# A change to a kernel

A Trainium2 kernel in Tile. Each change is traced through the code before it is run; then its result is given, and at the end why.

## The inputs

The reference program's inputs, by name, type and shape:

~~~text
L0_attn_a_x: float32 [2, 1024, 512]
L0_attn_a_w_in: float32 [2560, 512]
L0_attn_a_w_out: float32 [512, 512]
L0_attn_b_Wq1: float32 [512, 512]
L0_attn_b_Wq2: float32 [512, 512]
L0_attn_b_Wk: float32 [512, 512]
L0_attn_b_Wv: float32 [512, 512]
L0_attn_b_Wlam: float32 [512, 16]
L0_attn_b_Wo: float32 [512, 512]
L0_ffn_w_gate_up: float32 [4096, 512]
L0_ffn_w_proj: float32 [512, 2048]
~~~

## The kernel

This version passes the check below.

~~~python
import math
from contextlib import ExitStack
import concourse.bass as bass
import concourse.tile as tile
from concourse import mybir
from concourse.bass import ts
from concourse.masks import make_identity
from concourse._compat import with_exitstack
F32 = mybir.dt.float32
F32R = mybir.dt.float32r
BF = mybir.dt.bfloat16
AF = mybir.ActivationFunctionType
ALU = mybir.AluOpType
AX = mybir.AxisListType
P = 128
D = 512
NKC = D // P
NT = 2048
NTT = NT // P
SEQ = 1024
BLK = 512
TPB = BLK // P
NBLK = NT // BLK
HD = 32
CHUNK = 64
CPB = BLK // CHUNK
FF = 2048
NF = FF // P
LN_EPS = 1e-5
RMS_EPS = 1.1920928955078125e-07
A_MIN, A_MAX = 0.6, 0.9995
PREFIX_MIN = 1e-6
TERNARY_CUT = 0.501953125
SCALE_MIN = 1e-8
MASKED = -1e30
@with_exitstack
def kernel_body(
    ctx: ExitStack,
    tc: tile.TileContext,
    x: bass.AP,
    w_in_t: bass.AP,
    w_out_t: bass.AP,
    wq1: bass.AP,
    wq2: bass.AP,
    wk: bass.AP,
    wv: bass.AP,
    wlam: bass.AP,
    wo: bass.AP,
    w_gu: bass.AP,
    w_pt: bass.AP,
    out: bass.AP,
):
    nc = tc.nc
    const = ctx.enter_context(tc.tile_pool(name="const", bufs=1))
    xpool = ctx.enter_context(tc.tile_pool(name="xres", bufs=1))
    ps_pools = []
    def open_psum(s, name):
        ps_pools.append((
            s.enter_context(tc.tile_pool(name=f"ps_big_{name}", bufs=2, space=bass.MemoryType.PSUM)),
            s.enter_context(tc.tile_pool(name=f"ps_bank_{name}", bufs=4, space=bass.MemoryType.PSUM)),
        ))
    def big(name):
        return ps_pools[-1][0].tile([P, 2, BLK], F32, tag="big", name=name)
    def bank(name):
        return ps_pools[-1][1].tile([P, BLK], F32, tag="bank", name=name)
    xres = [xpool.tile([P, D], F32, tag=f"x{i}", name=f"x{i}") for i in range(NTT)]
    def load_x(lo, hi):
        for i in range(lo, hi):
            nc.sync.dma_start(out=xres[i], in_=x[ts(i, P), :])
    load_x(0, TPB)
    ident = const.tile([P, P], F32, name="ident")
    make_identity(nc, ident)
    ident16 = const.tile([P, P], BF, name="ident16")
    make_identity(nc, ident16)
    groupmean = const.tile([P, P], BF, name="groupmean")
    nc.vector.memset(groupmean, 0.0)
    for i in range(2):
        nc.vector.memset(groupmean[ts(i, 64), ts(i, 64)], 1.0 / 64)
    ffmean = const.tile([P, 1], F32, name="ffmean")
    nc.vector.memset(ffmean, 1.0 / FF)
    two = const.tile([P, 1], F32, name="two")
    nc.vector.memset(two, 2.0)
    ln_eps = const.tile([P, 1], F32, name="ln_eps")
    nc.vector.memset(ln_eps, LN_EPS)
    rms_eps = const.tile([P, 1], F32, name="rms_eps")
    nc.vector.memset(rms_eps, RMS_EPS)
    def layernorm_stats(pool, tiles, name):
        n = len(tiles)
        mv = pool.tile([P, n, 2], F32, tag="ln_mv", name=f"mv_{name}")
        for j, i in enumerate(tiles):
            st = pool.tile([P, 6], F32, tag="ln_st", name=f"st_{name}_{j}")
            nc.vector.bn_stats(st, xres[i])
            nc.vector.bn_aggr(mv[:, j, :], st)
        rstd = pool.tile([P, n], F32, tag="ln_rstd", name=f"rstd_{name}")
        nc.scalar.activation(rstd, mv[:, :, 1], AF.Sqrt, bias=ln_eps)
        nc.vector.reciprocal(rstd, rstd)
        return mv, rstd
    def normal_transposed(pool, i, j, mv, rstd, name, psum=bank):
        xn = pool.tile([P, D], F32, tag="xn", name=f"xn_{name}")
        nc.vector.tensor_scalar(
            xn, xres[i], mv[:, j, 0:1], rstd[:, j : j + 1], ALU.subtract, ALU.mult
        )
        pt = psum(f"xnt_{name}")
        for c in range(NKC):
            nc.tensor.transpose(pt[:, ts(c, P)], xn[:, ts(c, P)], ident)
        return pt.rearrange("p (c t) -> p c t", c=NKC)
    kept = ctx.enter_context(tc.tile_pool(name="kept", bufs=1, space=bass.MemoryType.DRAM))
    w_kept = [kept.tile([P, 3, D], F32R, tag=f"wk{f}", name=f"w_kept{f}") for f in range(NF)]
    def ternary_chunk(pool, f):
        w32 = pool.tile([P, 3, D], F32, tag="w32", name=f"w32_{f}")
        for e, src in enumerate((
            w_gu[f].rearrange("p c n -> p (c n)"),
            w_gu[NF + f].rearrange("p c n -> p (c n)"),
            w_pt[ts(f, P), :],
        )):
            nc.sync.dma_start(out=w32[:, e, :], in_=src)
        mag = pool.tile([P, 3, D], BF, tag="mag", name=f"mag{f}")
        nc.scalar.activation(mag, w32, AF.Abs)
        sign = pool.tile([P, 3, D], BF, tag="sign", name=f"sign{f}")
        nc.scalar.sign(sign, w32)
        scale = pool.tile([P, 3, D], BF, tag="scale", name=f"scale{f}")
        for e in range(3):
            pm = bank(f"pm{f}_{e}")
            nc.tensor.matmul(pm, groupmean, mag[:, e, :], start=True, stop=True)
            nc.scalar.copy(scale[:, e, :], pm)
        nc.vector.tensor_scalar(scale, scale, SCALE_MIN, None, ALU.max)
        one = pool.tile([P, 3, D], BF, tag="one", name=f"one{f}", bufs=1)
        nc.vector.scalar_tensor_tensor(one, scale, TERNARY_CUT, mag, ALU.mult, ALU.is_lt)
        nc.vector.tensor_sub(scale, scale, mag)
        nc.vector.tensor_add(scale, scale, mag)
        nc.vector.tensor_mul(scale, scale, one)
        nc.vector.tensor_mul(scale, scale, sign)
        w = pool.tile([P, 3, D], F32R, tag="w", name=f"w_made{f}", bufs=1)
        nc.scalar.copy(w, scale)
        nc.sync.dma_start(out=w_kept[f].bitcast(F32), in_=w.bitcast(F32))
    with ExitStack() as s:
        open_psum(s, "a")
        wa = s.enter_context(tc.tile_pool(name="wa", bufs=1))
        ap_ = s.enter_context(tc.tile_pool(name="a_act", bufs=2))
        tp = s.enter_context(tc.tile_pool(name="ternary", bufs=2))
        w_sec = []
        for i in range(5):
            w = wa.tile([P, NKC, D], F32, tag=f"w_in{i}", name=f"w_in{i}")
            nc.sync.dma_start(
                out=w, in_=w_in_t[:, ts(i, D)].rearrange("(c p) n -> p c n", p=P)
            )
            w_sec.append(w)
        w_q, w_k, w_v, w_a, w_g = w_sec
        load_x(TPB, 2 * TPB)
        w_out = wa.tile([P, NKC, D], F32, name="w_out")
        nc.sync.dma_start(out=w_out, in_=w_out_t.rearrange("(c p) n -> p c n", p=P))
        load_x(2 * TPB, NTT)
        headmean = wa.tile([P, NKC, 16], F32, name="headmean")
        nc.gpsimd.memset(headmean, 1.0 / HD)
        for base, sign in ((0, 1), (HD - 1, -1)):
            nc.gpsimd.affine_select(
                out=headmean, in_=headmean, compare_op=ALU.is_ge, fill=0.0, base=base,
                pattern=[[sign * P, NKC], [-sign * HD, 16]], channel_multiplier=sign,
            )
        headrow = wa.tile([16, NKC, P], F32, name="headrow")
        nc.gpsimd.memset(headrow, 1.0)
        for base, sign in ((0, 1), (HD - 1, -1)):
            nc.gpsimd.affine_select(
                out=headrow, in_=headrow, compare_op=ALU.is_ge, fill=0.0, base=base,
                pattern=[[sign * P, NKC], [sign, P]], channel_multiplier=-sign * HD,
            )
        goes_on = wa.tile([P, BLK], F32, name="goes_on")
        nc.gpsimd.memset(goes_on, 1.0)
        nc.gpsimd.memset(goes_on[:, 0:BLK:CHUNK], 0.0)
        a_start = []
        for i in range(2):
            z = wa.tile([P, BLK], F32, name=f"a_start{i}")
            nc.gpsimd.memset(z, 0.0)
            a_start.append(z)
        def a_input(t):
            tiles = range(t * TPB, (t + 1) * TPB)
            mv, rstd = layernorm_stats(ap_, tiles, f"a{t}")
            xt = ap_.tile([P, NKC, BLK], F32, tag="xt", name=f"a_xt{t}")
            for j, i in enumerate(tiles):
                pt = normal_transposed(ap_, i, j, mv, rstd, f"a{i}")
                nc.scalar.copy(xt[:, :, ts(j, P)], pt)
            return xt
        def project(po, w, c, xt):
            for k in range(NKC):
                nc.tensor.matmul(
                    po, w[:, k, ts(c, P)], xt[:, k, :], start=(k == 0), stop=(k == NKC - 1)
                )
        quantised = [range(0, 1), range(1, 6), range(6, 11), range(11, NF)]
        before = [None] * NKC
        xt = a_input(0)
        for t in range(NBLK):
            q = ap_.tile([P, NKC, BLK], F32, tag="q", name=f"q{t}", bufs=1)
            pss = bank(f"pss{t}")
            for c in range(NKC):
                pq = bank(f"pq{t}_{c}")
                project(pq, w_q, c, xt)
                nc.scalar.copy(q[:, c, :], pq)
                sq = ap_.tile([P, BLK], F32, tag="sq", name=f"sq{t}_{c}")
                nc.scalar.square(sq, pq)
                nc.tensor.matmul(
                    pss[:16, :], headmean[:, c, :], sq, start=(c == 0), stop=(c == NKC - 1)
                )
            rq = ap_.tile([16, BLK], F32, tag="rq", name=f"rq{t}")
            nc.scalar.activation(rq, pss[:16, :], AF.Sqrt, bias=rms_eps[:16])
            nc.vector.reciprocal(rq, rq)
            for f in quantised[t]:
                ternary_chunk(tp, f)
            yt = ap_.tile([P, NKC, BLK], F32, tag="yt", name=f"yt{t}", bufs=1)
            for c in range(NKC):
                n = f"{t}_{c}"
                kv, ag = big(f"kv{n}"), big(f"ag{n}")
                project(kv[:, 0, :], w_k, c, xt)
                project(kv[:, 1, :], w_v, c, xt)
                project(ag[:, 0, :], w_a, c, xt)
                project(ag[:, 1, :], w_g, c, xt)
                u = ap_.tile([P, BLK], F32, tag="u", name=f"u{n}")
                nc.scalar.activation(u, kv[:, 0, :], AF.Tanh)
                v = ap_.tile([P, BLK], F32, tag="v", name=f"v{n}")
                nc.scalar.copy(v, kv[:, 1, :])
                a = ap_.tile([P, BLK], F32, tag="a", name=f"a{n}")
                nc.scalar.activation(a, ag[:, 0, :], AF.Sigmoid, bias=two)
                gate = ap_.tile([P, BLK], F32, tag="gate", name=f"gate{n}")
                nc.scalar.activation(gate, ag[:, 1, :], AF.Sigmoid)
                nc.gpsimd.tensor_mul(u, u, v)
                nc.vector.tensor_scalar(a, a, A_MIN, A_MAX, ALU.max, ALU.min)
                start = a_start[c % 2]
                nc.vector.tensor_copy(start[:, 0:BLK:CHUNK], a[:, 0:BLK:CHUNK])
                nc.vector.memset(a[:, 0:BLK:CHUNK], 0.0)
                prefix = ap_.tile([P, BLK], F32, tag="prefix", name=f"prefix{n}")
                nc.vector.tensor_tensor_scan(prefix, a, start, 0.0, ALU.mult, ALU.add)
                inv = ap_.tile([P, BLK], F32, tag="inv", name=f"inv{n}")
                nc.vector.tensor_scalar(inv, prefix, PREFIX_MIN, None, ALU.max)
                nc.vector.reciprocal(inv, inv)
                nc.gpsimd.tensor_mul(u, u, inv)
                acc = ap_.tile([P, BLK], F32, tag="acc", name=f"acc{n}")
                nc.vector.tensor_tensor_scan(acc, goes_on, u, 0.0, ALU.mult, ALU.add)
                state = ap_.tile([P, CPB + 1], F32, tag=f"state{c}", name=f"state{n}")
                if t % (SEQ // BLK) == 0:
                    nc.vector.memset(state[:, 0:1], 0.0)
                else:
                    nc.vector.tensor_copy(state[:, 0:1], before[c][:, CPB : CPB + 1])
                nc.vector.tensor_tensor_scan(
                    state[:, 1 : CPB + 1],
                    acc[:, CHUNK - 1 : BLK : CHUNK],
                    prefix[:, CHUNK - 1 : BLK : CHUNK],
                    state[:, 0:1],
                    ALU.add,
                    ALU.mult,
                )
                before[c] = state
                nc.vector.tensor_tensor(
                    acc.rearrange("p (n i) -> p n i", i=CHUNK),
                    acc.rearrange("p (n i) -> p n i", i=CHUNK),
                    state[:, 0:CPB].unsqueeze(2).to_broadcast([P, CPB, CHUNK]),
                    ALU.add,
                )
                nc.gpsimd.tensor_mul(acc, acc, prefix)
                pr = bank(f"pr{n}")
                nc.tensor.matmul(pr, headrow[:, c, :], rq, start=True, stop=True)
                qn = ap_.tile([P, BLK], F32, tag="qn", name=f"qn{n}")
                nc.vector.tensor_mul(qn, pr, q[:, c, :])
                nc.vector.tensor_mul(acc, acc, qn)
                nc.gpsimd.tensor_sub(acc, acc, v)
                nc.vector.tensor_mul(acc, acc, gate)
                nc.gpsimd.tensor_add(yt[:, c, :], acc, v)
            if t + 1 < NBLK:
                xt = a_input(t + 1)
            for j in range(TPB):
                po = bank(f"a_out{t}_{j}")
                for k in range(NKC):
                    nc.tensor.matmul(
                        po, yt[:, k, ts(j, P)], w_out[:, k, :],
                        start=(k == 0), stop=(k == NKC - 1),
                    )
                xi = xres[t * TPB + j]
                nc.vector.tensor_add(xi, xi, po)
    rings = []
    def ring(name):
        return rings[-1].tile([P, BLK], F32, tag="ring", name=name)
    def feed_forward(which, store):
        with ExitStack() as s:
            wqp = s.enter_context(tc.tile_pool(name=f"wq{which}", bufs=1))
            ws = [wqp.tile([P, 3, D], F32R, tag=f"w{f}", name=f"w{which}_{f}") for f in range(NF)]
            fp = s.enter_context(tc.tile_pool(name=f"ff{which}", bufs=2))
            rings.append(
                s.enter_context(
                    tc.tile_pool(name=f"ff_ring{which}", bufs=4, space=bass.MemoryType.PSUM)
                )
            )
            ps_out = s.enter_context(
                tc.tile_pool(name=f"ff_out{which}", bufs=1, space=bass.MemoryType.PSUM)
            )
            def ff_input(t):
                tiles = range(t * TPB, (t + 1) * TPB)
                mv, rstd = layernorm_stats(fp, tiles, f"f{which}_{t}")
                xs = fp.tile([P, 2, NKC, BLK], F32R, tag="xs", name=f"xs{which}_{t}")
                for j, i in enumerate(tiles):
                    n = f"f{which}_{i}"
                    pt = normal_transposed(fp, i, j, mv, rstd, n, ring)
                    hi, lo = (xs[:, e, :, ts(j, P)] for e in range(2))
                    nc.scalar.copy(hi, pt)
                    nc.vector.tensor_sub(lo, pt, hi.bitcast(F32))
                return xs
            def gate_up(t, f, xs, ssq):
                n = f"{which}_{t}_{f}"
                pg, pu = ring(f"g{n}"), ring(f"u{n}")
                for part, po in enumerate((pg, pu)):
                    for k in range(NKC):
                        for e in range(2):
                            nc.tensor.matmul(
                                po, ws[f][:, part, ts(k, P)], xs[:, e, k, :],
                                start=(k == 0 and e == 0), stop=(k == NKC - 1 and e == 1),
                            )
                h = fp.tile([P, BLK], F32, tag="h", name=f"h{n}")
                nc.scalar.activation(h, pg, AF.Silu)
                nc.vector.tensor_mul(h, h, pu)
                hp = fp.tile([P, 2, BLK], F32R, tag="hs", name=f"hs{n}", bufs=3)
                nc.scalar.copy(hp[:, 0, :], h)
                nc.vector.tensor_sub(hp[:, 1, :], h, hp[:, 0, :].bitcast(F32))
                if f == 0:
                    nc.scalar.square(ssq, h)
                else:
                    sq = fp.tile([P, BLK], F32, tag="sq", name=f"sq{n}")
                    nc.scalar.square(sq, h)
                    nc.gpsimd.tensor_add(ssq, ssq, sq)
                return hp
            def down(f, hp, po):
                for j in range(TPB):
                    for e in range(2):
                        nc.tensor.matmul(
                            po[j], hp[:, e, ts(j, P)], ws[f][:, 2, :],
                            start=(f == 0 and e == 0), stop=(f == NF - 1 and e == 1),
                        )
            def finish_block(t, ssq, po):
                pm = ring(f"msq{which}_{t}")
                for j in range(TPB):
                    nc.tensor.matmul(
                        pm[:, j : j + 1], ssq[:, ts(j, P)], ffmean, start=True, stop=True
                    )
                inv = fp.tile([P, TPB], F32, tag="inv", name=f"inv{which}_{t}")
                nc.scalar.activation(inv, pm[:, :TPB], AF.Sqrt, bias=rms_eps)
                nc.vector.reciprocal(inv, inv)
                for j in range(TPB):
                    i = t * TPB + j
                    nc.vector.scalar_tensor_tensor(
                        xres[i], po[j], inv[:, j : j + 1], xres[i], ALU.mult, ALU.add
                    )
                    if store:
                        nc.sync.dma_start(out=out[ts(i, P), :], in_=xres[i])
            for f in range(NF):
                nc.sync.dma_start(out=ws[f].bitcast(F32), in_=w_kept[f].bitcast(F32))
            xs = ff_input(0)
            waiting = []
            def down_one():
                t, f, hp, po, ssq = waiting.pop(0)
                down(f, hp, po)
                if f == NF - 1:
                    finish_block(t, ssq, po)
            for t in range(NBLK):
                ssq = fp.tile([P, BLK], F32, tag="ssq", name=f"ssq{which}_{t}")
                po = [
                    ps_out.tile([P, BLK], F32, tag=f"out{j}", name=f"f_out{which}_{t}_{j}")
                    for j in range(TPB)
                ]
                for f in range(NF):
                    hp = gate_up(t, f, xs, ssq)
                    if waiting:
                        down_one()
                    waiting.append((t, f, hp, po, ssq))
                    if f == NF // 2 and t + 1 < NBLK:
                        xs_next = ff_input(t + 1)
                xs = xs_next
            while waiting:
                down_one()
            rings.pop()
    feed_forward(0, False)
    NQ = SEQ // P
    NG = 4
    NH = 16
    QB = BLK // P
    HV = HD + 1
    with ExitStack() as s:
        b1 = s.enter_context(tc.tile_pool(name="b_one", bufs=1))
        b2 = s.enter_context(tc.tile_pool(name="b_two", bufs=2))
        ps_ring = s.enter_context(
            tc.tile_pool(name="b_ring", bufs=7, space=bass.MemoryType.PSUM)
        )
        ps_y = s.enter_context(tc.tile_pool(name="b_y", bufs=1, space=bass.MemoryType.PSUM))
        kd = s.enter_context(tc.tile_pool(name="b_dram", bufs=2, space=bass.MemoryType.DRAM))
        def ring_bank(name, dtype=F32):
            return ps_ring.tile(
                [P, BLK if dtype == F32 else 2 * BLK], dtype, tag="ring", name=name
            )
        causal = b1.tile([P, P], F32, name="causal")
        nc.gpsimd.memset(causal, 0.0)
        nc.gpsimd.affine_select(
            out=causal, in_=causal, compare_op=ALU.is_ge, fill=MASKED, base=0,
            pattern=[[-1, P]], channel_multiplier=1,
        )
        ones = b1.tile([P, P], BF, name="ones")
        nc.gpsimd.memset(ones, 1.0)
        head_of = b1.tile([32 + NH, NKC, P], F32, name="head_of")
        nc.gpsimd.memset(head_of, 0.0)
        for base in (0, 32):
            nc.gpsimd.affine_select(
                out=head_of, in_=head_of, compare_op=ALU.not_equal, fill=1.0, base=base,
                pattern=[[8, 2], [1, 2], [2, 4], [0, HD]], channel_multiplier=-1,
            )
        rows_of = [slice(0, NH), slice(32, 32 + NH)]
        maxima = []
        for i in range(4):
            m = b1.tile([P, QB, P], BF, name=f"maxima{i}")
            nc.gpsimd.memset(m, 0.0)
            maxima.append(m)
        w_l = b1.tile([P, NKC, NH], F32, name="w_l")
        nc.sync.dma_start(out=w_l, in_=wlam.rearrange("(c p) n -> p c n", p=P))
        val = b1.tile([P, NQ, NH + 1, HV], F32, name="val")
        nc.gpsimd.memset(val[:, :, :, HD:HV], 1.0)
        nc.gpsimd.memset(val[:, :, NH, 0:HD], 0.0)
        pairs = [
            (b, g, p, par)
            for b in range(NT // SEQ) for g in range(NG) for p in range(2) for par in range(2)
        ]
        stats, xts, scratch, stacks, nmax, lams, totals, shares = {}, {}, {}, {}, {}, {}, {}, {}
        def load_weights(b, g):
            w = b2.tile([P, NKC, D], F32, tag="w", name=f"w_qk{b}_{g}")
            src = wq1 if g < 2 else wq2
            nc.sync.dma_start(
                out=w[:, :, 0:256],
                in_=src[:, ts(g % 2, 256)].rearrange("(c p) n -> p c n", p=P),
            )
            nc.sync.dma_start(
                out=w[:, :, 256:384], in_=wk[:, ts(g, P)].rearrange("(c p) n -> p c n", p=P)
            )
            return w
        def normal_stats(b):
            stats[b] = layernorm_stats(b2, range(b * NQ, (b + 1) * NQ), f"b{b}")
            xts[b] = b1.tile([P, NKC, SEQ], F32, tag="xt", name=f"b_xt{b}")
        def normalise(b, j):
            i = b * NQ + j
            pt = normal_transposed(b2, i, j, *stats[b], f"b{i}", ring_bank)
            nc.scalar.copy(xts[b][:, :, ts(j, P)], pt)
        def values(b, w_v):
            xt = xts[b]
            for j in range(NQ):
                pv = ring_bank(f"pv{b}_{j}")
                for k in range(NKC):
                    nc.tensor.matmul(
                        pv, xt[:, k, ts(j, P)], w_v[:, k, :], start=(k == 0), stop=(k == NKC - 1)
                    )
                nc.vector.tensor_copy(
                    val[:, j, 0:NH, 0:HD], pv.rearrange("p (h d) -> p h d", d=HD)
                )
        def load_values(b):
            w_v = b2.tile([P, NKC, D], F32, tag="w", name=f"w_v{b}")
            nc.sync.dma_start(out=w_v, in_=wv.rearrange("(c p) n -> p c n", p=P))
            return w_v
        def lambdas(b):
            lam = b1.tile([32 + NH, SEQ], F32, tag="lam", name=f"lam{b}")
            for e in range(2):
                po = ring_bank(f"pl{b}_{e}")
                for k in range(NKC):
                    nc.tensor.matmul(
                        po[rows_of[1]], w_l[:, k, :], xts[b][:, k, ts(e, BLK)],
                        start=(k == 0), stop=(k == NKC - 1),
                    )
                nc.scalar.activation(lam[rows_of[1], ts(e, BLK)], po[rows_of[1]], AF.Sigmoid)
            lams[b] = lam
        def project(b, g, kind, e, w):
            n = f"{b}_{g}_{kind}"
            po = ring_bank(f"pq{n}_{e}")
            for k in range(NKC):
                nc.tensor.matmul(
                    po, w[:, k, ts(kind, P)], xts[b][:, k, ts(e, BLK)],
                    start=(k == 0), stop=(k == NKC - 1),
                )
            parts = b2.tile([P, 2, BLK], F32R, tag="parts", name=f"parts{n}_{e}")
            hi, lo = parts[:, 0, :], parts[:, 1, :]
            if kind == 2:
                nc.scalar.copy(hi, po)
                nc.vector.tensor_sub(lo, po, hi.bitcast(F32))
            else:
                scale = 1.0 / math.sqrt(HD)
                nc.scalar.mul(hi, po, scale)
                nc.vector.scalar_tensor_tensor(
                    lo, po, scale, hi.bitcast(F32), ALU.mult, ALU.subtract
                )
            if e == 0:
                scratch[b, g, kind] = kd.tile([4, 2, HD, SEQ], F32, tag=f"sc{kind}", name=f"sc{n}")
            sc = scratch[b, g, kind]
            for r in range(2):
                for i in range(4):
                    nc.sync.dma_start(
                        out=sc[i, r, :, ts(e, BLK)], in_=parts[ts(i, HD), r, :].bitcast(F32)
                    )
        def load_stack(b, g, kind, i):
            n = f"{b}_{g}_{kind}_{i}"
            sc = scratch[b, g, kind]
            if kind == 2:
                st = b2.tile([P, SEQ], F32R, tag="ks", name=f"ks{n}", bufs=4)
                for r in range(4):
                    nc.sync.dma_start(out=st[ts(r, HD)].bitcast(F32), in_=sc[i, r // 2])
            else:
                st = b2.tile([P, SEQ], F32R, tag="qs", name=f"qs{n}", bufs=6)
                for r in range(2):
                    nc.sync.dma_start(
                        out=st[ts(r, 2 * HD)].bitcast(F32),
                        in_=sc[i].rearrange("e d n -> (e d) n"),
                    )
            stacks[b, g, kind, i] = st
        def load_stacks(pair):
            b, g, p, par = pair
            for e in range(2):
                if par == 0:
                    load_stack(b, g, 2, 2 * p + e)
                load_stack(b, g, par, 2 * p + e)
        def operands(pair, e):
            b, g, p, par = pair
            i = 2 * p + e
            return stacks[b, g, 2, i], stacks[b, g, par, i], 4 * g + i
        def name(pair):
            return "_".join(map(str, pair))
        max_banks = [
            [(0, 0, 128, (0, 1)), (1, 0, 256, (0, 1)), (2, 0, 384, (0,)), (2, 0, 384, (1,))],
            [(j, 0, 512, (e,)) for j in (3, 4) for e in range(2)],
            [(4, 512, 128, (0, 1)), (5, 0, 512, (0,)), (5, 0, 512, (1,))],
            [(5, 512, 256, (0, 1)), (6, 0, 512, (0,)), (6, 0, 512, (1,))],
            [(6, 512, 384, (0,)), (6, 512, 384, (1,)), (7, 0, 512, (0,))],
            [(7, 0, 512, (1,)), (7, 512, 512, (0,)), (7, 512, 512, (1,))],
        ]
        def maxima_step(pair, step):
            if step == 0:
                nmax[pair] = b2.tile([P, 2, NQ, 2], F32, tag="nmax", name=f"nmax{name(pair)}")
            for i, (j, first, nk, heads) in enumerate(max_banks[step]):
                po = ring_bank(f"s{name(pair)}_{step}_{i}")[:, : len(heads) * nk]
                po = po.rearrange("p (e n) -> p e n", n=nk)
                for x, e in enumerate(heads):
                    ks, qs, _ = operands(pair, e)
                    nc.tensor.matmul(
                        po[:, x, :], qs[:, ts(j, P)], ks[:, first : first + nk],
                        start=True, stop=True,
                    )
                if first + nk == (j + 1) * P:
                    diagonal = po[:, :, nk - P :]
                    nc.vector.tensor_tensor(
                        diagonal, diagonal,
                        causal.unsqueeze(1).to_broadcast([P, len(heads), P]), ALU.add,
                    )
                nc.vector.tensor_reduce(
                    nmax[pair][:, first // BLK, j, heads[0] : heads[-1] + 1], po,
                    AX.X, ALU.max, negate=True,
                )
        turned = {}
        n_maxima = [0]
        def split_maxima(pair, half):
            m = maxima[n_maxima[0] % 4]
            n_maxima[0] += 1
            src = nmax[pair][:, 0, ts(half, QB), :]
            if half:
                nc.vector.tensor_tensor(src, src, nmax[pair][:, 1, ts(half, QB), :], ALU.min)
            part = m.rearrange("p j (d e r) -> p j d e r", d=2, e=2)
            rest = b2.tile([P, QB, 2], F32, tag="mrest", name=f"mrest{name(pair)}_{half}")
            nc.gpsimd.tensor_copy(part[:, :, 0, :, 0], src)
            nc.gpsimd.tensor_sub(rest, src, part[:, :, 0, :, 0])
            nc.gpsimd.tensor_copy(part[:, :, 0, :, 1], rest)
            nc.gpsimd.tensor_sub(part[:, :, 0, :, 2], rest, part[:, :, 0, :, 1])
            nc.gpsimd.tensor_copy(part[:, :, 1, :, 0:3], part[:, :, 0, :, 0:3])
            turned[pair, half] = m
        def turn_maxima(pair, half):
            m = turned[pair, half]
            po = ring_bank(f"mt{name(pair)}_{half}", BF)[:, 0:BLK]
            for j in range(QB):
                nc.tensor.transpose(po[:, ts(j, P)], m[:, j, :], ident16)
            mt = b2.tile([P, BLK], BF, tag="mt", name=f"mt_s{name(pair)}_{half}", bufs=4)
            nc.vector.tensor_copy(mt, po)
            turned[pair, half] = mt
        units = [(qb, kb) for qb in range(2) for kb in range((qb + 1) * QB)]
        outs = {}
        def weights_step(pair, step):
            made, banks = [], {}
            for u in (2 * step, 2 * step + 1):
                qb, kb = units[u]
                lo = max(0, kb - qb * QB) * P
                made.append((u, kb, lo, BLK - lo, kb >= qb * QB))
            for u, kb, lo, nq, _ in made:
                for e in range(2):
                    ks, qs, _ = operands(pair, e)
                    banks[u, e] = ring_bank(f"t{name(pair)}_{u}_{e}")
                    q0 = (qb + 1) * BLK - nq
                    nc.tensor.matmul(
                        banks[u, e][:, :nq], ks[:, ts(kb, P)], qs[:, q0 : q0 + nq],
                        start=True, stop=False,
                    )
            for i, (u, kb, lo, nq, _) in enumerate(made):
                for e in range(2):
                    rows = slice(64 * i + 32 * e, 64 * i + 32 * e + 3)
                    nc.tensor.matmul(
                        banks[u, e][:, :nq], ones[rows], turned[pair, qb][rows, lo:],
                        start=False, stop=True,
                    )
            steps = []
            for u, kb, lo, nq, diagonal in made:
                pr = b2.tile([P, 2, BLK], F32, tag="pr", name=f"pr{name(pair)}_{u}", bufs=4)
                for e in range(2):
                    nc.scalar.activation(pr[:, e, :nq], banks[u, e][:, :nq], AF.Exp)
                if diagonal:
                    nc.gpsimd.affine_select(
                        out=pr[:, :, :P], in_=pr[:, :, :P], compare_op=ALU.is_ge, fill=0.0,
                        base=0, pattern=[[0, 2], [1, P]], channel_multiplier=-1,
                    )
                steps.append((pair, u, pr))
            return steps
        def weigh(pair, u, pr):
            b, g, p, par = pair
            qb, kb = units[u]
            lo = max(0, kb - qb * QB) * P
            if kb == 0:
                outs[pair] = ps_y.tile([P, BLK], F32, tag="y", name=f"y{name(pair)}_{qb}")
            y = outs[pair]
            last = kb == (qb + 1) * QB - 1
            for e in range(2):
                h = operands(pair, e)[2]
                nc.tensor.matmul(
                    y[64 * e : 64 * e + 64, lo:],
                    val[:, kb].rearrange("p h d -> p (h d)")[:, HV * h : HV * h + 64],
                    pr[:, e, : BLK - lo],
                    start=(kb == 0), stop=last,
                )
            if not last:
                return
            ys = b2.tile([P, BLK], F32, tag="ys", name=f"ys{name(pair)}_{qb}")
            c = g % 2
            if par == 0 and p == 0 and g % 2 == 0 and qb == 0:
                if g == 0:
                    totals[b] = b1.tile([32 + NH, SEQ], F32, tag="tot", name=f"tot{b}")
                    nc.gpsimd.memset(totals[b], 1.0)
                shares[b, g // 2] = b1.tile(
                    [P, NKC, SEQ], F32, tag=f"share{g // 2}", name=f"share{b}_{g // 2}"
                )
            nc.scalar.copy(ys, y)
            for e in range(2):
                i = 2 * p + e
                nc.sync.dma_start(
                    out=shares[b, g // 2][ts(i, HD), 2 * c + par, ts(qb, BLK)],
                    in_=ys[64 * e : 64 * e + HD],
                )
                h = 8 * c + 2 * i + par
                nc.sync.dma_start(
                    out=totals[b][32 * (g // 2) + h : 32 * (g // 2) + h + 1, ts(qb, BLK)],
                    in_=ys[64 * e + HD : 64 * e + HV],
                )
        def divide(b):
            for e in range(2):
                part = totals[b][:, ts(e, BLK)]
                nc.vector.reciprocal(part, part)
            part = totals[b][rows_of[1]]
            nc.vector.tensor_mul(part, part, lams[b][rows_of[1]])
        def combine(b, c, e):
            y1, y2 = (shares[b, half][:, c, ts(e, BLK)] for half in range(2))
            for half, y in enumerate((y1, y2)):
                r = ring_bank(f"r{b}_{c}_{e}_{half}")
                nc.tensor.matmul(
                    r, head_of[rows_of[half], c, :], totals[b][rows_of[half], ts(e, BLK)],
                    start=True, stop=True,
                )
                nc.vector.tensor_mul(y, y, r)
            nc.gpsimd.tensor_sub(y1, y1, y2)
        def load_out(b):
            w_o = b2.tile([P, NKC, D], F32, tag="w", name=f"w_o{b}")
            nc.sync.dma_start(out=w_o, in_=wo.rearrange("(c p) n -> p c n", p=P))
            return w_o
        def project_out(b, j, w_o):
            po = ring_bank(f"b_out{b}_{j}")
            for k in range(NKC):
                nc.tensor.matmul(
                    po, shares[b, 0][:, k, ts(j, P)], w_o[:, k, :],
                    start=(k == 0), stop=(k == NKC - 1),
                )
            xi = xres[b * NQ + j]
            nc.vector.tensor_add(xi, xi, po)
        STEPS = len(max_banks)
        beside = {}
        def at(n, step, f, *args):
            beside.setdefault((n, step), []).append((f, args))
        held = {}
        def hold(key, f, *args):
            held[key] = f(*args)
        for n, pair in enumerate(pairs):
            b, g, p, par = pair
            following = pairs[n + 1] if n + 1 < len(pairs) else None
            if following:
                at(n, 2, split_maxima, following, 0)
                at(n, 3, turn_maxima, following, 0)
                at(n + 1, 0, split_maxima, following, 1)
                at(n + 1, 1, turn_maxima, following, 1)
            if n + 2 < len(pairs):
                at(n, 1, load_stacks, pairs[n + 2])
            nb, ng = divmod(4 * b + g + 1, NG)
            if p == 0 and nb < NT // SEQ:
                def part(kind, e, nb=nb, ng=ng):
                    return lambda: project(nb, ng, kind, e, held["w", nb, ng])
                if par == 0:
                    at(n, 0, lambda nb=nb, ng=ng: hold(("w", nb, ng), load_weights, nb, ng))
                    for t, kind, e in ((1, 2, 0), (2, 2, 1), (4, 0, 0), (5, 0, 1)):
                        at(n, t, part(kind, e))
                else:
                    for t, e in ((2, 0), (4, 1)):
                        at(n, t, part(1, e))
            if g == 2 and p == 1 and b + 1 < NT // SEQ:
                if par == 0:
                    at(n, 0, normal_stats, b + 1)
                for t in range(4):
                    at(n, 1 + t, normalise, b + 1, 4 * par + t)
            if g == 3 and p == 1 and b + 1 < NT // SEQ:
                if par == 0:
                    at(n, 0, lambda b=b: hold(("v", b + 1), load_values, b + 1))
                else:
                    at(n + 1, 0, lambda b=b: values(b + 1, held["v", b + 1]))
                    at(n + 1, 0, lambda b=b: hold(("o", b), load_out, b))
                    at(n + 1, 1, lambda b=b: divide(b))
                    at(n + 1, 1, lambda b=b: lambdas(b + 1))
                    for e in range(2):
                        for c in range(NKC):
                            at(n + 1, 2 + 2 * e + c // 2, combine, b, c, e)
                    for j in range(NQ):
                        m, t = (n + 1, 5) if j < 2 else (n + 2, (j - 2) // 3)
                        at(m, t, lambda b=b, j=j: project_out(b, j, held["o", b]))
        normal_stats(0)
        w0, wv0 = load_weights(0, 0), load_values(0)
        for j in range(NQ):
            normalise(0, j)
        for kind in (2, 0, 1):
            for e in range(2):
                project(0, 0, kind, e, w0)
        load_stacks(pairs[0])
        load_stacks(pairs[1])
        values(0, wv0)
        lambdas(0)
        for step in range(STEPS):
            maxima_step(pairs[0], step)
            if step == 1:
                split_maxima(pairs[0], 0)
        split_maxima(pairs[0], 1)
        turn_maxima(pairs[0], 0)
        turn_maxima(pairs[0], 1)
        ordered = ExitStack()
        ordered.enter_context(tc.manual_schedule(engines={mybir.EngineType.PE}))
        waiting = []
        for n, pair in enumerate(pairs):
            for step in range(STEPS):
                made = weights_step(pair, step)
                for w in waiting:
                    weigh(*w)
                waiting = made
                for f, args in beside.get((n, step), ()):
                    f(*args)
                if n + 1 < len(pairs):
                    maxima_step(pairs[n + 1], step)
        for w in waiting:
            weigh(*w)
        ordered.close()
        w_o = load_out(1)
        divide(1)
        for e in range(2):
            for c in range(NKC):
                combine(1, c, e)
            for j in range(e * QB, (e + 1) * QB):
                project_out(1, j, w_o)
    feed_forward(1, True)
_INS = [
    "x", "w_in_t", "w_out_t", "wq1", "wq2", "wk", "wv", "wlam", "wo", "w_gu", "w_pt",
]
def kernel(
    L0_attn_a_x,
    L0_attn_a_w_in,
    L0_attn_a_w_out,
    L0_attn_b_Wq1,
    L0_attn_b_Wq2,
    L0_attn_b_Wk,
    L0_attn_b_Wv,
    L0_attn_b_Wlam,
    L0_attn_b_Wo,
    L0_ffn_w_gate_up,
    L0_ffn_w_proj,
):
    import numpy as _np
    import concourse.bacc as _bacc
    from concourse.bass_utils import run_bass_kernel_spmd as _run
    shape = _np.shape(L0_attn_a_x)
    gate_up = _np.asarray(L0_ffn_w_gate_up).reshape(2 * NF, P, NKC, P).transpose(0, 3, 2, 1)
    def by_parity(w):
        w = _np.asarray(w).reshape(D, 2, 4, 2, HD)
        return w.transpose(0, 1, 3, 2, 4).reshape(D, D)
    given = [
        _np.asarray(L0_attn_a_x).reshape(NT, D),
        _np.asarray(L0_attn_a_w_in).T,
        _np.asarray(L0_attn_a_w_out).T,
        by_parity(L0_attn_b_Wq1),
        by_parity(L0_attn_b_Wq2),
        L0_attn_b_Wk,
        L0_attn_b_Wv,
        L0_attn_b_Wlam,
        by_parity(_np.asarray(L0_attn_b_Wo).T).T,
        gate_up,
        _np.asarray(L0_ffn_w_proj).T,
    ]
    nc = _bacc.Bacc("TRN2", target_bir_lowering=False, num_devices=1)
    arrays, args = {}, []
    for name, a in zip(_INS, given):
        a = _np.ascontiguousarray(a)
        arrays[f"in_{name}_dram"] = a
        args.append(
            nc.dram_tensor(
                f"in_{name}_dram", a.shape, mybir.dt.from_np(a.dtype), kind="ExternalInput"
            ).ap()
        )
    args.append(nc.dram_tensor("out_dram", (NT, D), F32, kind="ExternalOutput").ap())
    with tile.TileContext(nc) as tc:
        kernel_body(tc, *args)
    r = _run(nc, [arrays], core_ids=[0])
    return _np.asarray(r.results[0]["out_dram"]).reshape(shape)
~~~

## The check

Each version is built for the chip and then run in the instruction-level simulator with its race detector on. The run must end, and the outputs must be finite and agree with the reference within bounds. A version can fail by a data race, a semaphore race, a deadlock, NaN or inf, wrong values, a read of memory that it has not written, or a refusal by the build. The simulator fills memory that was never written with NaN and refuses most reads of bytes that still belong to an earlier tile. Tile gives a tile its slot at its first write; tiles of one tag take their slots in the order in which the code first writes them, while other ready work may be reordered; a deadlock over slots is found when the kernel is built.

## Change 1, to the kernel above

~~~diff
--- before.py
+++ after.py
@@ -106,33 +106,36 @@
         return pt.rearrange("p (c t) -> p c t", c=NKC)
     kept = ctx.enter_context(tc.tile_pool(name="kept", bufs=1, space=bass.MemoryType.DRAM))
     w_kept = [kept.tile([P, 3, D], F32R, tag=f"wk{f}", name=f"w_kept{f}") for f in range(NF)]
-    def ternary_chunk(pool, f):
-        w32 = pool.tile([P, 3, D], F32, tag="w32", name=f"w32_{f}")
-        for e, src in enumerate((
-            w_gu[f].rearrange("p c n -> p (c n)"),
-            w_gu[NF + f].rearrange("p c n -> p (c n)"),
-            w_pt[ts(f, P), :],
-        )):
-            nc.sync.dma_start(out=w32[:, e, :], in_=src)
-        mag = pool.tile([P, 3, D], BF, tag="mag", name=f"mag{f}")
-        nc.scalar.activation(mag, w32, AF.Abs)
-        sign = pool.tile([P, 3, D], BF, tag="sign", name=f"sign{f}")
-        nc.scalar.sign(sign, w32)
-        scale = pool.tile([P, 3, D], BF, tag="scale", name=f"scale{f}")
-        for e in range(3):
-            pm = bank(f"pm{f}_{e}")
-            nc.tensor.matmul(pm, groupmean, mag[:, e, :], start=True, stop=True)
-            nc.scalar.copy(scale[:, e, :], pm)
-        nc.vector.tensor_scalar(scale, scale, SCALE_MIN, None, ALU.max)
-        one = pool.tile([P, 3, D], BF, tag="one", name=f"one{f}", bufs=1)
-        nc.vector.scalar_tensor_tensor(one, scale, TERNARY_CUT, mag, ALU.mult, ALU.is_lt)
-        nc.vector.tensor_sub(scale, scale, mag)
-        nc.vector.tensor_add(scale, scale, mag)
-        nc.vector.tensor_mul(scale, scale, one)
-        nc.vector.tensor_mul(scale, scale, sign)
-        w = pool.tile([P, 3, D], F32R, tag="w", name=f"w_made{f}", bufs=1)
-        nc.scalar.copy(w, scale)
-        nc.sync.dma_start(out=w_kept[f].bitcast(F32), in_=w.bitcast(F32))
+    W_EARLY = 11
+    class Ternary:
+        def __init__(self, pool, f, tiles):
+            self.pool, self.f, self.n = pool, f, f"{f}_{tiles[0]}"
+            self.shape = [P, len(tiles), D]
+            self.w = pool.tile(self.shape, F32R, tag="w32", name=f"w32_{self.n}")
+            w32 = self.w.bitcast(F32)
+            for i, e in enumerate(tiles):
+                src = w_pt[ts(f, P), :] if e == 2 else w_gu[e * NF + f].rearrange("p c n -> p (c n)")
+                nc.sync.dma_start(out=w32[:, i, :], in_=src)
+            self.mag = pool.tile(self.shape, BF, tag="mag", name=f"mag{self.n}")
+            nc.scalar.activation(self.mag, w32, AF.Abs)
+            self.sign = pool.tile(self.shape, BF, tag="sign", name=f"sign{self.n}")
+            nc.scalar.sign(self.sign, w32)
+            self.scale = None
+        def mean(self, i, psum):
+            if self.scale is None:
+                self.scale = self.pool.tile(self.shape, BF, tag="scale", name=f"scale{self.n}")
+            pm = psum(f"pm{self.n}_{i}")
+            nc.tensor.matmul(pm, groupmean, self.mag[:, i, :], start=True, stop=True)
+            nc.scalar.copy(self.scale[:, i, :], pm)
+        def finish(self, dst):
+            scale, mag = self.scale, self.mag
+            nc.vector.tensor_scalar(scale, scale, SCALE_MIN, None, ALU.max)
+            one = self.pool.tile(self.shape, BF, tag="one", name=f"one{self.n}", bufs=1)
+            nc.vector.scalar_tensor_tensor(one, scale, TERNARY_CUT, mag, ALU.mult, ALU.is_lt)
+            nc.vector.tensor_sub(scale, scale, mag)
+            nc.vector.tensor_add(scale, scale, mag)
+            nc.vector.tensor_mul(scale, scale, one)
+            nc.vector.tensor_mul(dst, scale, self.sign)
     with ExitStack() as s:
         open_psum(s, "a")
         wa = s.enter_context(tc.tile_pool(name="wa", bufs=1))
@@ -172,47 +175,91 @@
             z = wa.tile([P, BLK], F32, name=f"a_start{i}")
             nc.gpsimd.memset(z, 0.0)
             a_start.append(z)
-        def a_input(t):
-            tiles = range(t * TPB, (t + 1) * TPB)
-            mv, rstd = layernorm_stats(ap_, tiles, f"a{t}")
-            xt = ap_.tile([P, NKC, BLK], F32, tag="xt", name=f"a_xt{t}")
-            for j, i in enumerate(tiles):
-                pt = normal_transposed(ap_, i, j, mv, rstd, f"a{i}")
-                nc.scalar.copy(xt[:, :, ts(j, P)], pt)
-            return xt
+        class Input:
+            def __init__(self, t):
+                self.t = t
+                self.tiles = range(t * TPB, (t + 1) * TPB)
+                self.mv, self.rstd = layernorm_stats(ap_, self.tiles, f"a{t}")
+                self.xt = ap_.tile([P, NKC, BLK], F32, tag="xt", name=f"a_xt{t}")
+                self.xn = {}
+            def normal(self, j):
+                i = self.tiles[j]
+                xn = ap_.tile([P, D], F32, tag="xn", name=f"xn_a{i}")
+                nc.vector.tensor_scalar(
+                    xn, xres[i], self.mv[:, j, 0:1], self.rstd[:, j : j + 1],
+                    ALU.subtract, ALU.mult,
+                )
+                self.xn[j] = xn
+            def turn(self, j):
+                pt = bank(f"xnt_a{self.tiles[j]}")
+                for c in range(NKC):
+                    nc.tensor.transpose(pt[:, ts(c, P)], self.xn[j][:, ts(c, P)], ident)
+                nc.scalar.copy(self.xt[:, :, ts(j, P)], pt.rearrange("p (c t) -> p c t", c=NKC))
         def project(po, w, c, xt):
             for k in range(NKC):
                 nc.tensor.matmul(
                     po, w[:, k, ts(c, P)], xt[:, k, :], start=(k == 0), stop=(k == NKC - 1)
                 )
-        quantised = [range(0, 1), range(1, 6), range(6, 11), range(11, NF)]
-        before = [None] * NKC
-        xt = a_input(0)
-        for t in range(NBLK):
-            q = ap_.tile([P, NKC, BLK], F32, tag="q", name=f"q{t}", bufs=1)
+        def queries(t, xt):
+            q = ap_.tile([P, NKC, BLK], F32, tag="q", name=f"q{t}")
             pss = bank(f"pss{t}")
+            late = []
+            def mean_square(c, sq):
+                nc.tensor.matmul(
+                    pss[:16, :], headmean[:, c, :], sq, start=(c == 0), stop=(c == NKC - 1)
+                )
             for c in range(NKC):
                 pq = bank(f"pq{t}_{c}")
                 project(pq, w_q, c, xt)
                 nc.scalar.copy(q[:, c, :], pq)
                 sq = ap_.tile([P, BLK], F32, tag="sq", name=f"sq{t}_{c}")
                 nc.scalar.square(sq, pq)
-                nc.tensor.matmul(
-                    pss[:16, :], headmean[:, c, :], sq, start=(c == 0), stop=(c == NKC - 1)
-                )
+                if late:
+                    mean_square(*late.pop())
+                late.append((c, sq))
+                if t and c < 3:
+                    quantise(c)
+            mean_square(*late.pop())
             rq = ap_.tile([16, BLK], F32, tag="rq", name=f"rq{t}")
             nc.scalar.activation(rq, pss[:16, :], AF.Sqrt, bias=rms_eps[:16])
             nc.vector.reciprocal(rq, rq)
-            for f in quantised[t]:
-                ternary_chunk(tp, f)
+            if t:
+                quantise(3)
+            return q, rq
+        chunk = [Ternary(tp, 0, range(3))]
+        def quantise(i):
+            now = chunk[0]
+            if now is None:
+                return
+            if i < 3:
+                now.mean(i, bank)
+                return
+            now.finish(now.w)
+            nc.sync.dma_start(out=w_kept[now.f].bitcast(F32), in_=now.w.bitcast(F32))
+            chunk[0] = Ternary(tp, now.f + 1, range(3)) if now.f + 1 < W_EARLY else None
+        s.enter_context(tc.manual_schedule(engines={mybir.EngineType.PE}))
+        before = [None] * NKC
+        first = Input(0)
+        for j in range(TPB):
+            first.normal(j)
+            first.turn(j)
+        xt = first.xt
+        q, rq = queries(0, xt)
+        for t in range(NBLK):
             yt = ap_.tile([P, NKC, BLK], F32, tag="yt", name=f"yt{t}", bufs=1)
+            following = None
             for c in range(NKC):
                 n = f"{t}_{c}"
                 kv, ag = big(f"kv{n}"), big(f"ag{n}")
                 project(kv[:, 0, :], w_k, c, xt)
                 project(kv[:, 1, :], w_v, c, xt)
+                if c:
+                    quantise(c - 1)
                 project(ag[:, 0, :], w_a, c, xt)
                 project(ag[:, 1, :], w_g, c, xt)
+                if following and c > 1:
+                    for j in (2 * c - 4, 2 * c - 3):
+                        following.turn(j)
                 u = ap_.tile([P, BLK], F32, tag="u", name=f"u{n}")
                 nc.scalar.activation(u, kv[:, 0, :], AF.Tanh)
                 v = ap_.tile([P, BLK], F32, tag="v", name=f"v{n}")
@@ -263,8 +310,18 @@
                 nc.gpsimd.tensor_sub(acc, acc, v)
                 nc.vector.tensor_mul(acc, acc, gate)
                 nc.gpsimd.tensor_add(yt[:, c, :], acc, v)
-            if t + 1 < NBLK:
-                xt = a_input(t + 1)
+                if t + 1 < NBLK and c < 2:
+                    if c == 0:
+                        following = Input(t + 1)
+                    following.normal(0 if c == 0 else 1)
+                if c == NKC - 1:
+                    quantise(3)
+                if following and c == 2:
+                    following.normal(2)
+                    following.normal(3)
+            if following:
+                xt = following.xt
+                q_next, rq_next = queries(t + 1, xt)
             for j in range(TPB):
                 po = bank(f"a_out{t}_{j}")
                 for k in range(NKC):
@@ -274,6 +331,10 @@
                     )
                 xi = xres[t * TPB + j]
                 nc.vector.tensor_add(xi, xi, po)
+                if following:
+                    quantise(j)
+            if following:
+                q, rq = q_next, rq_next
     rings = []
     def ring(name):
         return rings[-1].tile([P, BLK], F32, tag="ring", name=name)
@@ -347,7 +408,7 @@
                     )
                     if store:
                         nc.sync.dma_start(out=out[ts(i, P), :], in_=xres[i])
-            for f in range(NF):
+            for f in range(NF if which else W_EARLY):
                 nc.sync.dma_start(out=ws[f].bitcast(F32), in_=w_kept[f].bitcast(F32))
             xs = ff_input(0)
             waiting = []
@@ -363,6 +424,15 @@
                     for j in range(TPB)
                 ]
                 for f in range(NF):
+                    late = W_EARLY + f // 2
+                    if which == 0 and t == 0 and f % 2 == 0 and late < NF:
+                        for e in range(3):
+                            part = Ternary(fp, late, range(e, e + 1))
+                            part.mean(0, ring)
+                            part.finish(ws[late][:, e : e + 1, :])
+                        nc.sync.dma_start(
+                            out=w_kept[late].bitcast(F32), in_=ws[late].bitcast(F32)
+                        )
                     hp = gate_up(t, f, xs, ssq)
                     if waiting:
                         down_one()
~~~

### Trace

1. The hunks in order.
 - `ternary_chunk` becomes `class Ternary` (tags `w32`, `mag`, `sign`, `scale`, `one`) with the steps `__init__`, `mean`, `finish`. Tag `w` is dropped, and `W_EARLY = 11` is new.
 - `a_input` becomes `class Input` with `normal` and `turn` (tags `xn`, `xt`, one `bank` tile per turn).
 - `queries(t, xt)` takes over the query projection. `q` goes from one slot to two, and `mean_square` is delayed by one `c`.
 - `quantise(i)` replaces the loop over `quantised`. `manual_schedule` is set for PE in the first phase.
 - The loop over `t, c` gets calls of `quantise`, `normal` and `turn`. The output loop gets `quantise(j)`.
 - `feed_forward` loads only `W_EARLY` chunks when `which` is 0, and makes the late ones itself inside the loop over `f` at `t == 0`.

2. Space in the first phase, in bytes per partition.
 - const: 512 + 256 + 256 + 4·32 = 1152. xres: 16·2048 = 32768.
 - `wa`: 5·8192 + 8192 + 256 + 2048 + 2048 + 2·2048 = 57600.
 - `ap_`: statistics 3·64 = 192; `xn` 4096; `xt` 16384; `q` 16384; `sq` 4096; `rq` 4096; `yt` 8192; eight tags of 4096 = 32768; `state` 4·2·64 = 512. Sum 86720.
 - `tp`: `w32` 12288, `mag`, `sign`, `scale` 6144 each, `one` 3072. Sum 33792.
 - Total 212032. The Trainium skill's SBUF page gives 224 − 16 ≈ 208 KiB, which is 212992. It fits by 960 bytes, given 32-byte padding and that approximate limit. PSUM is 2·2 + 4 = 8 banks.

3. Space in `feed_forward(0, ...)`. The passing contents are 33920 + 98304 for `ws` + 61696 for `fp` = 193920. The one-plane Ternary adds 4096 + 3·2048 + 1024 = 11264, giving 205184. It fits with more than 7 KiB to spare.

4. `Ternary` operands. `self.w` is F32R and the loads go through `w32 = self.w.bitcast(F32)`, the same bytes. Abs and sign read `w32`. `finish(now.w)` then overwrites with `nc.vector.tensor_mul(dst, scale, self.sign)`, which Tile's tracking of accesses orders after both reads. The store to `w_kept` reads after that write. VectorE writing F32R to SBUF is already the form of `nc.vector.tensor_sub(lo, pt, hi.bitcast(F32))`, and the product has the same BF inputs as the old last `tensor_mul`. One difference is rounding: the old product went to BF before the copy. `scale` was made BF before it and `sign` is ±1 or 0, so the product is exact either way.

5. Can the PE order block on slots? In `queries(1)`, the bank tiles are first written as pq0, pm0, pq1, pss, pm1, pq2, pm2, pq3. Only pss stays, until the Sqrt; the other three slots rotate, each drained by ScalarE copies or squares that need nothing later on PE. The `sq` tag has two slots: `sq` of c = 2 waits for `mean_square(0)`, issued at c = 1. That closes.

6. `normal` and `turn`: `xn` has two slots. At t = 0, `normal(0)` comes at the end of c = 0 and `normal(1)` at the end of c = 1. At c = 2, `turn(0)` and `turn(1)` run (2c − 4 = 0, 2c − 3 = 1) before `normal(2)`, `normal(3)`. At c = 3, `turn(2)`, `turn(3)`. Every turn has its producer earlier in the code, and slots are freed before their next first write. `following.xt` is complete before `queries(t + 1, xt)`. The statistics read `xres` tiles of block t + 1, while the output loop changes only those of block t.

7. `q` and `rq`: `queries(1)` writes the second slots while slot 0 was last read by c = 3's `pr` and `qn`. `queries(2)` reuses slot 0 after t = 0's readers. The names are swapped after the output loop by `q, rq = q_next, rq_next`. No loss there.

8. Does the sequence of `quantise` calls finish all of chunks 0 to 10? A chunk is stored only at `quantise(3)`, by `nc.sync.dma_start(out=w_kept[now.f].bitcast(F32), ...)`.
 - `queries(0)`: the guards `if t and c < 3` and `if t:` are false. No call.
 - t = 0, loop over c: `if c: quantise(c - 1)` gives 0, 1, 2, then `quantise(3)` at c = 3. Chunk 0 is stored and Ternary(1) begun.
 - `queries(1)`: calls 0, 1, 2, 3. Chunk 1 is stored.
 - Output loop of t = 0, with `following` set: `quantise(j)` for j = 0 to 3. Chunk 2 is stored.
 - t = 1 stores chunks 3, 4, 5, and t = 2 stores 6, 7, 8.
 - t = 3, loop over c: chunk 9 is stored. `following` stays None, because `t + 1 < NBLK` is 4 < 4. So neither `queries` nor `quantise(j)` is called again.
 The count is 4 + 3 + 3 = 10, against `W_EARLY = 11`.

9. What becomes of chunk 10? The call that stores chunk 9 evaluates `Ternary(tp, now.f + 1, range(3)) if now.f + 1 < W_EARLY`, and 10 < 11 holds. It therefore loads `w32` and computes `mag` and `sign`; no `mean` or `finish` follows. No line after the loop over t drains `chunk[0]` before `rings = []`.

10. Does the late path cover it? `late = W_EARLY + f // 2` with even f gives 11, 12, 13, 14, 15 at f = 0, 2, 4, 6, 8; at f = 10 it gives 16, stopped by `late < NF`. Chunk 10 is never `late`. `ws[11]` is made at f = 0 and `ws[15]` at f = 8, before `gate_up` uses them at f = 11 and f = 15, so the others hold.

11. The reader: `for f in range(NF if which else W_EARLY)` runs f = 0 to 10 and issues `nc.sync.dma_start(out=ws[f].bitcast(F32), in_=w_kept[f].bitcast(F32))`. At f = 10 it reads `w_kept[10]`, a DRAM tile that nothing has written. It has had no first write, hence no slot either. If the bytes are read regardless, they are NaN filler, and `ws[10]` then feeds `gate_up` and `down` for every block.

12. Remaining place: Ternary's `ring` tile in `feed_forward`. `ring` has four slots; `pm` is drained by a ScalarE copy into `scale`, and the accumulating `po` tiles sit in their own pool of four banks. No clash of banks.

13. Weighing. The space total is tight yet fits, and the slot orders close. One fault is certain on every schedule: ten chunks are stored in the first phase, five late, and `w_kept[10]` is read without a writer. It is met at the eleventh load of the first `feed_forward`, before any NaN could travel to an output. The forecast is a read of memory never written; NaN downstream is the second way it could show.

Verdict before the run: it reads memory that it has not written, or goes out of bounds (chance of passing: 3 in 100).

### Result

The version produced NaN or inf.

~~~text
NonfiniteError: w_kept10_115 has 196608 nan elements, 100%
~~~

## Trying a fix

Steps 8 to 11 found it: `w_kept10_115` is `w_kept[10]`, whose 128 · 3 · 512 = 196608 elements are all filler. The guard on `quantise(j)` drops the last output loop's four calls. Dropping it completes chunk 10 and keeps `W_EARLY = 11`.

~~~diff
--- before.py
+++ after.py
@@ -332,6 +332,5 @@
                 xi = xres[t * TPB + j]
                 nc.vector.tensor_add(xi, xi, po)
-                if following:
-                    quantise(j)
+                quantise(j)
             if following:
                 q, rq = q_next, rq_next
~~~

The sequence now completes 3 + 3 + 3 + 2 = 11 chunks, 0 to 10, and the last `quantise(3)` sets `chunk[0]` to None, so all eleven loads have a writer. No tile size changes. The new `mean` calls follow the pattern of earlier output loops, each bank drained by a ScalarE copy. The remaining risk lies in the late chunks inside `feed_forward`, which the first fault may have hidden; their order and space look sound. Chance of passing: 93 in 100.

The patched version passed the check.

The run passes, so `w_kept[10]` now has its store before its load, and the late path of the first `feed_forward` hid no second fault. The patch cures the fault and gives up no part of the change. It adds four `quantise` calls among the last output projections: three issue one matmul each, and the fourth finishes and stores chunk 10. By the same count, four such calls after the loop over t would also give chunk 10 its store (not run). The patched version was not run on a chip.

## Why change 1 failed

The rule is from the code: a load from `w_kept` needs a store by an earlier instruction, and no ordering of instructions can supply a store that was never issued. Before the change, the ranges in `quantised` covered 0 to `NF - 1` and each call of `ternary_chunk` ended in its store. On a chip, `ws[10]` would hold whatever that memory contained, in both feed-forward passes (not run).

The trace in hindsight. The forecast had the right cause, although it ranked the unwritten read ahead of the NaN by which the message reports it. Steps 8 to 11 decided it, and their count of 4 + 3 + 3 stores is right when recounted.

Step 11 is wrong in what "hence no slot either" suggests, that the tile had no memory: the message reports a `w_kept10` tile with all its elements, so the tile had memory, filled with NaN. That clause was a guess about the builder.

The patched version passes with the same pools, so the tight space total of step 2 (212032 bytes recounted, 960 below 208 KiB) and the slot orders of steps 5 and 6 did not stop the build or the run.

To carry over. When work is split between a stepwise producer called from a loop nest and a later remainder path, count the finishing calls over all trips, the skipped first and last ones included, and compare the count with the constant at which the remainder starts and the loads end.
